# A change to a kernel

A Trainium2 kernel in raw Bass. Each change is traced through the code before it is run; then its result is given, and at the end why.

## The inputs

From the reference program:

~~~python
kernel_name = 'mk_adj_resnorm_d2_adj_r2_2d7a57'
~~~

The reference program's inputs, by name, type and shape:

~~~text
x: float32 [128, 64, 512]
adj: float32 [64, 64]
L0_gnn_bias: float32 [512]
L1_gnn_W_lang: float32 [512, 512]
L1_gnn_W_grav: float32 [512, 512]
L1_gnn_W_V: float32 [512, 512]
L1_gnn_W_O: float32 [512, 512]
L1_gnn_gate_logit: float32 []
L1_gnn_log_sigma: float32 []
~~~

## The kernel

This version passes the check below. Parts that the changes do not touch are left out, as marked.

~~~python
from contextlib import ExitStack
import concourse.bass as bass
from concourse import mybir
F32 = mybir.dt.float32
F16 = mybir.dt.float16
BF16 = mybir.dt.bfloat16
ALU = mybir.AluOpType
ACT = mybir.ActivationFunctionType
X_AXIS = mybir.AxisListType.X
P = 128
EPS_LN = 1e-5
EPS_DEG = 1e-8
EPS_NORM_SQ = 1e-16
TINY = 1e-30
FP16_NORM = 2048.0
# ... lines 16 to 22 stand in the diff
    def next(self):
        return Group(self.half + self.parity, 1 - self.parity)
    def prev(self):
        return Group(self.half - 1 + self.parity, 1 - self.parity)
    def count(self, per_group, n):
        return self.half * (2 * per_group) + (per_group * self.parity + n)
def resnorm_graph_kernel(nc, x, adj, bias, w_lang, w_grav, w_v, w_o, gate, log_sigma, out):
    B, N, D = x.shape
    DC = D // P
    GB = 8
# ... lines 33 to 45 left out
    with ctx:
        def sb(name, shape, dt=F32):
            return ctx.enter_context(nc.sbuf_tensor(name, shape, dt))
# ... lines 49 to 96 left out
        w_raw = {n: sb(f"w_raw_{n}", [P, DC, D]) for n in ("lang", "grav")}
        w_raw["v"] = uv[:, :, :, :].bitcast(F32).rearrange("p a b c -> p (a b c)").rearrange("p (c d) -> p c d", c=DC)
        w_raw["o"] = o
        wo_t = sb("wo_t", [P, DC, D])
        l_f32 = {"lang": sb("l_lang_f32", [P, NBLK * P]), "grav": sb("l_grav_f32", [P, NBLK * P])}
        m_f32 = sb("m_f32", [P, DC, D])
        square = [t[:, :, :, :, :].bitcast(F32).rearrange("p c b s n -> p (c b s n)") for t in (p_hi, p_lo)]
        l_hi = {s: sb(f"l_{s}_hi", [P, NBLK, P], F16) for s in ("lang", "grav")}
        l_lo = {s: sb(f"l_{s}_lo", [P, NBLK, P], F16) for s in ("lang", "grav")}
        m_hi = sb("m_hi", [P, DC, D], F16)
        m_lo = sb("m_lo", [P, DC, D], F16)
        ident = sb("ident", [P, P])
# ... lines 109 to 120 left out
        wbase = sb("wbase", [P, 1])
        wscale = sb("wscale", [P, 1])
        ones16 = sb("ones16", [P, P], BF16)
        xssq = sb("xssq", [P, PAIRS])
        xsum = sb("xsum", [P, 1], BF16)
        xbase = sb("xbase", [P, 1])
        xscale = sb("xscale", [P, 1])
        xback = sb("xback", [P, 1])
        xinv = [sb(f"xinv{i}", [P, 1]) for i in range(2)]
        not_eye = sb("not_eye", [P, N])
        mask = sb("mask", [P, N])
        bias_b = sb("bias_b", [P, D])
        gate_b = sb("gate_b", [P, 1])
# ... lines 134 to 141 left out
        minus_half = sb("minus_half", [P, GB])
# ... lines 143 to 154 left out
        front = [bank(f"front{i}") for i in range(2)]
# ... lines 156 to 159 left out
        ku_bank = [ps_k, *front, ps_t]
        last_ku_bank = [ps_k, *front, proj[0]]
        weight_bank = [*proj, ps_t]
        v_loaded = sem("v_loaded")
        w_rows_loaded = {n: [sem(f"w_{n}{e}_loaded") for e in range(DC)] for n in ("lang", "grav")}
# ... lines 165 to 172 left out
        l_copied = sem("l_copied")
        g_copied = sem("g_copied")
        m_copied = sem("m_copied")
        wot_done = sem("wot_done")
        wot_copied = sem("wot_copied")
# ... lines 178 to 189 left out
        xsum_ready = sem("xsum_ready")
        xnorm_done = sem("xnorm_done")
        xbase_ready = sem("xbase_ready")
        xscale_ready = sem("xscale_ready")
        xback_ready = sem("xback_ready")
        xinv_ready = sem("xinv_ready")
        xscaled_ready = sem("xscaled_ready")
# ... lines 197 to 203 left out
        y_ready = sem("y_ready")
# ... lines 205 to 249 left out
        o_moved = sem("o_moved")
# ... lines 251 to 256 left out
        L, GR = slice(0, N), slice(N, P)
# ... lines 258 to 331 left out
        def _(pe):
# ... lines 333 to 341 left out
            def mix(g, a, first=False):
                passes = ((wmix, x_in[0]),) if first else ((wmix_hi, x_hi), (wmix_lo, x_hi), (wmix_hi, x_lo))
                for n, (w, x_part) in enumerate(passes):
                    for q in range(2):
                        half = slice(q * N, (q + 1) * N)
                        for side in range(2):
                            mm = pe.matmul(front[q][side * N:(side + 1) * N, :], w[half, :], x_part[half, 2 * a + side, :],
                                           start=(n == 0), stop=(n == len(passes) - 1))
                mm.then_inc(l0_done, 1)
            def x_norm(g):
                pe.matmul(ps_v[:, XN:XN + 1], ones16[:, :], xsum[:, :], start=True, stop=True).then_inc(xnorm_done, 1)
            def project(g, j, first, attended=None, mixed=None):
# ... lines 354 to 367 left out
                for n, (k, a, b) in enumerate(passes):
                    if attended and n == len(passes) - 1:
                        attend_waits(*attended)
                    if mixed and n == len(passes) - 1:
                        mix_waits(mixed, 1)
                    mm = pe.matmul(proj[j % 3][:, :], a[s][:, blk(k, c), :], b[g.parity][:, k, :],
                                   start=(n == 0), stop=(n == len(passes) - 1))
                mm.then_inc(proj_done, 1)
            def values(g, p, first=False):
# ... lines 377 to 383 left out
                for n, (k, a, b) in enumerate(passes):
                    if first and p == 0 and n % 3 == 0:
                        pe.wait_ge(wt_lo, 2 + k + 1)
                    for q in range(2):
                        rows = (p // 2 * 2 + q) * P + p % 2 * N
                        mm = pe.matmul(proj[j % 3][q * N:(q + 1) * N, :], a[g.parity][:, k, rows:rows + N], b[:, k, :],
                                       start=(n == 0), stop=(n == len(passes) - 1))
                mm.then_inc(proj_done, 1)
            def gram(g, first):
                pe.wait_ge(phi_ready, g.count(8, 8))
                pe.wait_ge(plo_ready, g.count(8, 8))
                if not first:
                    pe.wait_ge(sum_ready, g.prev().count(4, 4))
                passes = [(c, a, t) for c in range(DC)
                          for a, t in ((p_hi, ht_hi), (p_hi, ht_lo), (p_lo, ht_hi))]
                for b in range(GB):
                    for n, (c, a, t) in enumerate(passes):
                        mm = pe.matmul(ps_t[:, b * N:(b + 1) * N],
                                       a[:, c, b, :, :].rearrange("p s n -> p (s n)"),
                                       t[g.parity][:, c, b * N:(b + 1) * N],
# ... lines 404 to 412 stand in the diff
                    pe.wait_ge(ktlo_ready, g.prev().count(1, 1))
                pe.matmul(ps_v[:, :], w_spread[:, :], r_sb[:, :],
                          start=True, stop=True, skip_group_check=True).then_inc(spread_done, 1)
            def symmetrise(g, mixed=None):
                pe.wait_ge(t_ready, g.count(1, 1))
                for b in range(GB):
                    if mixed and b == GB - 1:
                        mix_waits(mixed, 0)
                    pe.matmul(ps_t[L, b * N:(b + 1) * N], t_sb[:, b * N:(b + 1) * N],
                              eye_l[:, :], start=False, stop=True, skip_group_check=True)
                    mm = pe.matmul(ps_v[GR, b * N:(b + 1) * N], r_sb[:, b * N:(b + 1) * N],
                                   eye_g[:, :], start=False, stop=True, skip_group_check=True)
                mm.then_inc(sym_done, 1)
            def last_kernel_t(g):
                pe.wait_ge(ks_ready, g.count(1, 1))
                for b in (0, 2, 1, 3, 4, 6, 5, 7):
                    p, q = b // 4 * 2 + b % 2, b // 2 % 2
# ... lines 430 to 439 stand in the diff
                        mm = pe.matmul(ps_v[q * N:(q + 1) * N, p * N:(p + 1) * N],
                                       part[:, b * N:(b + 1) * N], eye2_16[:, :],
                                       start=(n == 0 and b in (0, 2)), stop=(n == 1), skip_group_check=True)
                mm.then_inc(kt_done, 1)
            def attend_waits(g, a, nxt):
# ... lines 445 to 447 left out
                if nxt:
                    pe.wait_ge(y_ready, nxt.count(4, 3 + a))
            def attend(g, a, banks, on_residual=()):
                passes = ((kt_hi, u_hi), (kt_hi, u_lo), (kt_lo, u_hi))
                for n, (kt, u) in enumerate(passes):
                    for q in range(2):
                        half = slice(q * N, (q + 1) * N)
                        for side in range(2):
                            mm = pe.matmul(banks[2 * a + q][side * N:(side + 1) * N, :], kt[half, 2 * a + side, :],
                                           u[half, 2 * a + side, :], start=(n == 0 and 2 * a + q not in on_residual),
                                           stop=(n == len(passes) - 1))
                mm.then_inc(ku_done, 1)
            def last_residual(g, p):
                if p == 0:
                    pe.wait_ge(last_ready, 2)
                if p < 2:
                    pe.wait_ge(sum_ready, g.prev().count(4, (1, 2)[p]))
                elif p == 2:
                    pe.wait_ge(sum_ready, g.prev().count(4, 3))
                pe.matmul(last_ku_bank[p][:, :], ident_ku[:, :], h[g.parity][:, p, :], start=True, stop=False)
# ... lines 468 to 472 left out
                    attend(g, a, last_ku_bank, on_residual=(0, 1, 2))
            def iteration(g, has_prev, has_next, has_split, has_square):
                first = not has_prev
# ... lines 476 to 501 stand in the diff
                project(g, 6, first, (before, 1, nxt) if has_prev else None)
                if has_prev:
                    attend(before, 1, ku_bank)
                project(g, 7, first)
# ... lines 506 to 509 left out
                elif has_next:
                    values(g, 0)
                    gram(g, first)
# ... lines 513 to 520 stand in the diff
                    last_residual(g, 1)
                    gram(g, first)
                    values(g, 0)
                    values(g, 1)
                    spread(g, first, None)
                    symmetrise(g)
                    values(g, 2)
                    values(g, 3)
                    last_residual(g, 2)
            def gram_of(s):
# ... lines 531 to 536 stand in the diff
                            mm.then_inc(gw_done, 1)
            pe.wait_ge(dve_const, 1)
            keep_warm(WARM_START)
            gram_of("lang")
            pe.wait_ge(dve_const, 7)
# ... lines 542 to 562 stand in the diff
            for k in range(DC):
                pe.wait_ge(g_copied, k + 1)
                for v in range(DC):
                    mm = pe.matmul(weight_bank[k][:, :], w_raw["v"][:, v, k * P:(k + 1) * P],
                                   wo_t[:, v, :], start=(v == 0), stop=(v == DC - 1))
                mm.then_inc(gw_done, 1)
                if k == 0:
                    pe.wait_ge(sq_summed, 2)
                    pe.matmul(ps_k[:, 0:2], ones[:, :], ssq[:, 0:2], start=True, stop=True).then_inc(norm_done, 1)
                    pe.wait_ge(xsum_ready, 1)
                    x_norm(Group(0, 1))
            run(pe, iteration, back)
        @block.scalar
        def _(act):
            def x_squares(g, p, first=False):
                act.wait_ge(x_loaded[g.parity], g.half * 32 + 32)
                if p == 0 and not first:
                    act.wait_ge(xsum_ready, g.prev().count(1, 0))
                act.activation(x_square[:, p, :], x_in[g.parity][:, p, :], ACT.Square,
                               accum_out=xssq[:, p:p + 1]).then_inc(xssq_ready, 1)
            def x_scaled(g, p):
                act.wait_ge(xscale_ready, g.prev().count(1, 1))
                act.activation(x_in[g.parity][:, p, :], x_in[g.parity][:, p, :], ACT.Copy,
                               scale=xscale[:, 0:1]).then_inc(xscaled_ready, 1)
            def x_high(g, p):
                act.wait_ge(l0_done, g.prev().count(2, p // 2 + 1))
                act.wait_ge(xscaled_ready, g.prev().count(4, p + 1))
                act.activation(x_hi[:, p, :], x_in[g.parity][:, p, :], ACT.Copy).then_inc(xhi_ready, 1)
            def h_high(g, p):
                act.wait_ge(h_ready, g.count(4, p + 1))
                act.activation(h_hi[:, p, :], h[g.parity][:, p, :], ACT.Copy).then_inc(hhi_ready, 1)
            def p_high(g, j, first):
                if j == 0 and not first:
                    act.wait_ge(gram_done, g.prev().count(1, 1))
                act.wait_ge(proj_done, g.count(12, j + 1))
                act.activation(p_hi[:, j % 4, :, j // 4, :], by_batch(proj[j % 3]),
                               ACT.Copy).then_inc(phi_ready, 1)
            def u_high(g, p):
                act.wait_ge(proj_done, g.count(12, 9 + p))
                act.activation(u_hi[:, p, :], proj[(8 + p) % 3][:, :], ACT.Copy).then_inc(uhi_ready, 1)
            def t_copy(g, first):
                act.wait_ge(gram_done, g.count(1, 1))
                if not first:
                    act.wait_ge(sim_ready, g.prev().count(1, 1))
                act.activation(t_sb[:, :], ps_t[:, :], ACT.Copy).then_inc(t_ready, 1)
# ... lines 608 to 610 left out
            def exponent(g, first=False):
# ... lines 612 to 614 left out
                act.activation(e_sb[GR, :], ps_v[GR, :], ACT.Exp, scale=cexp[GR, 0:1]).then_inc(exp_ready, 1)
            def ks_high(g):
                act.wait_ge(ks_ready, g.count(1, 1))
                act.activation(ks_hi[:, :], ks_sb[:, :], ACT.Copy).then_inc(kshi_ready, 1)
            def kt_high(g):
                act.wait_ge(kt_done, g.count(1, 1))
                act.activation(kt_hi[:, :, :], ps_v[:, 0:PAIRS * N].rearrange("p (a n) -> p a n", a=PAIRS),
                               ACT.Copy).then_inc(kthi_ready, 1)
            def last_normalise(g, p):
                act.wait_ge(o_moved, g.prev().count(16, 32))
                act.wait_ge(nmr2_ready, g.count(1, 1 + p // 2))
                act.activation(o[:, p, :], last_ku_bank[p][:, :], ACT.Identity, scale=rstd2[:, p:p + 1],
                               bias=nmr2[:, p:p + 1]).then_inc(out_ready, 1)
            def normalise(g, p):
                act.wait_ge(nmr2_ready, g.count(1, 1))
                act.activation(o[:, p, :], o[:, p, :], ACT.Identity, scale=rstd2[:, p:p + 1],
                               bias=nmr2[:, p:p + 1]).then_inc(out_ready, 1)
            def m_high(half):
                act.wait_ge(scale_ready, 3)
                ks = slice(2 * half, 2 * half + 2)
                act.activation(m_hi[:, ks, :], m_f32[:, ks, :], ACT.Copy, scale=up[:, 2:3]).then_inc(wt_hi, 1)
# ... lines 636 to 639 left out
            def iteration(g, has_prev, has_next, has_split, has_square):
                first = not has_prev
# ... lines 642 to 707 stand in the diff
                    normalise(before, 0)
                    rectify(g)
# ... lines 710 to 712 left out
                    u_high(g, 2)
                    normalise(before, 3)
                    u_high(g, 3)
            for k in range(DC):
                act.wait_ge(gw_done, k + 1)
                if k:
                    act.activation(l_f32["lang"][:, blk(k, 0) * P:blk(k, k) * P], weight_bank[k][:, 0:k * P], ACT.Copy)
                act.activation(l_f32["lang"][:, blk(k, k) * P:(blk(k, k) + 1) * P],
                               weight_bank[k][:, k * P:(k + 1) * P], ACT.Copy, scale=0.5).then_inc(l_copied, 1)
            act.wait_ge(l_copied, DC)
            act.activation(square[0][:, 0:NBLK * P], l_f32["lang"][:, :], ACT.Square,
                           accum_out=ssq[:, 0:1]).then_inc(sq_summed, 1)
            act.wait_ge(wmix_ready, 1)
# ... lines 726 to 732 stand in the diff
            act.activation(gexp[:, :], gate_b[:, :], ACT.Exp, scale=-1.0).then_inc(act_const, 1)
            act.activation(sexp[:, :], lsig_b[:, :], ACT.Exp, scale=-2.0).then_inc(act_const, 1)
            for p in range(PAIRS):
                x_squares(Group(0, 1), p, first=True)
            act.wait_ge(g_copied, DC)
            act.activation(square[1][:, 0:NBLK * P], l_f32["grav"][:, :], ACT.Square,
                           accum_out=ssq[:, 1:2]).then_inc(sq_summed, 1)
            for s_n, s in enumerate(("lang", "grav")):
                act.wait_ge(scale_ready, 1)
                act.activation(l_hi[s][:, :, :].rearrange("p a b -> p (a b)"), l_f32[s][:, :], ACT.Copy,
                               scale=up[:, s_n:s_n + 1]).then_inc(wt_hi, 1)
            for p in range(PAIRS):
                x_scaled(Group(0, 1), p)
                x_high(Group(0, 1), p)
            act.wait_ge(sq_summed, 2)
            for k in range(DC):
                act.wait_ge(m_copied, k + 1)
                act.activation(square[0][:, k * D:(k + 1) * D], m_f32[:, k, :], ACT.Square,
# ... lines 751 to 754 left out
        def _(dve):
            def first_bias(g, p):
                dve.wait_ge(l0_done, g.count(2, p // 2 + 1))
                dve.tensor_tensor(y[:, MIXED[p], :], front[p % 2][:, :], bias_b[:, :], ALU.add).then_inc(y_ready, 1)
            def add_bias(g, p):
                dve.wait_ge(xinv_ready, g.prev().count(1, 1))
                dve.wait_ge(l0_done, g.count(2, p // 2 + 1))
                dve.scalar_tensor_tensor(out=y[:, MIXED[p], :], in0=front[p % 2][:, :], scalar=xinv[g.parity][:, 0:1],
                                         in1=bias_b[:, :], op0=ALU.mult, op1=ALU.add).then_inc(y_ready, 1)
            def x_sum(g):
                dve.wait_ge(xssq_ready, g.prev().count(4, 4))
                with nc.allow_low_precision(reason="sets a scale only, which is divided out again"):
                    dve.reduce_sum(xsum[:, :], xssq[:, :], X_AXIS).then_inc(xsum_ready, 1)
            def x_base(g):
                dve.wait_ge(xnorm_done, g.prev().count(1, 1))
                dve.tensor_scalar(xbase[:, :], ps_v[:, XN:XN + 1], X_TINY, X_NORM ** -2,
                                  ALU.max, ALU.mult).then_inc(xbase_ready, 1)
            def x_inverse(g):
                dve.wait_ge(xback_ready, g.prev().count(1, 1))
                dve.reciprocal(xinv[g.parity][:, :], xback[:, :]).then_inc(xinv_ready, 1)
            def row_stats(g, p):
                dve.wait_ge(y_ready, g.count(4, p + 1))
                dve.bn_stats(stats1[:, MIXED[p], :], y[:, MIXED[p], :]).then_inc(stats1_ready, 1)
# ... lines 778 to 780 left out
            def norm_rows(g, p, readers=None):
                dve.wait_ge(rstd1_ready, g.count(1, 1))
                if readers:
                    dve.wait_ge(sum_ready, readers.count(4, p + 1))
                dve.tensor_scalar(h[g.parity][:, p, :], y[:, p, :], mv1[:, p, 0:1], rstd1[:, p:p + 1],
                                  ALU.subtract, ALU.mult).then_inc(h_ready, 1)
# ... lines 787 to 790 left out
            def u_low(g, p):
                dve.wait_ge(uhi_ready, g.count(4, p + 1))
                dve.tensor_tensor(u_lo[:, p, :], proj[(8 + p) % 3][:, :], u_hi[:, p, :],
                                  ALU.subtract).then_inc(ulo_ready, 1)
            def kt_low(g):
                dve.wait_ge(kthi_ready, g.count(1, 1))
                dve.tensor_tensor(kt_lo[:, :, :], ps_v[:, 0:PAIRS * N].rearrange("p (a n) -> p a n", a=PAIRS),
                                  kt_hi[:, :, :], ALU.subtract).then_inc(ktlo_ready, 1)
            def p_low(g, j):
                dve.wait_ge(phi_ready, g.count(8, j + 1))
                dve.tensor_tensor(p_lo[:, j % 4, :, j // 4, :], by_batch(proj[j % 3]),
                                  p_hi[:, j % 4, :, j // 4, :], ALU.subtract).then_inc(plo_ready, 1)
# ... lines 803 to 819 left out
            def gravities(g):
                dve.wait_ge(exp_ready, g.count(1, 1))
                dve.scalar_tensor_tensor(out=by_batch(a_sb, N, P), in0=by_batch(e_sb, N, P), scalar=1.0,
                                         in1=over_batches(mask, N, P), op0=ALU.min,
                                         op1=ALU.mult).then_inc(grav_ready, 1)
# ... lines 825 to 828 left out
            def scaled_sums(g):
                dve.wait_ge(deg_ready, g.count(5, 1))
                dve.wait_ge(rr_ready, g.count(1, 1))
                dve.tensor_tensor(degr[:, :], deg[:, :], rr[:, :], ALU.mult).then_inc(deg_ready, 1)
# ... lines 833 to 866 left out
            def m_scale():
                dve.wait_ge(norm_done, 2)
                dve.reduce_sum(ssq_all[:, 2:3], ps_k[:, 2:2 + DC], X_AXIS).then_inc(norm_copied, 1)
                dve.wait_ge(norm_copied, 2)
                dve.tensor_scalar(ssq_all[:, 2:3], ssq_all[:, 2:3], TINY, None, ALU.max).then_inc(norm_copied, 1)
                dve.wait_ge(norm_pow, 2)
                dve.tensor_scalar(up[:, 2:3], rnorm[:, 2:3], FP16_NORM, None, ALU.mult).then_inc(scale_ready, 1)
                dve.wait_ge(scale_ready, 3)
                dve.reciprocal(down[:, 2:3], up[:, 2:3]).then_inc(scale_ready, 1)
                dve.wait_ge(scale_ready, 4)
                dve.wait_ge(dve_const, 12)
                dve.tensor_scalar(kt_scale[:, :], wside[:, :], FP16_NORM, None, ALU.mult)
                dve.tensor_scalar(ku_scale[:, :], down[:, 2:3], 1.0 / FP16_NORM, None, ALU.mult)
                dve.tensor_scalar(ku_unit[:, :], up[:, 2:3], FP16_NORM, None, ALU.mult).then_inc(scale_ready, 1)
                dve.wait_ge(scale_ready, 5)
                dve.tensor_tensor(ku_unit_sq[:, :], ku_unit[:, :], ku_unit[:, :], ALU.mult).then_inc(scale_ready, 1)
                dve.tensor_scalar(ident_ku[:, :], ident[:, :], ku_unit[:, 0:1], None, ALU.mult).then_inc(last_ready, 1)
                dve.wait_ge(scale_ready, 6)
                dve.tensor_scalar(eps_last[:, :], eps_ln[:, :], ku_unit_sq[:, 0:1], None, ALU.mult).then_inc(last_ready, 1)
# ... lines 886 to 889 left out
            def back(g):
# ... lines 891 to 903 left out
                def moments(half):
                    dve.wait_ge(stats2_ready, g.count(4, 2 * half + 2))
                    dve.tensor_scalar(hold[:, :], stats2[:, 0, 0:1], 1.0, None, ALU.mult)
                    for p in (2 * half, 2 * half + 1):
                        dve.bn_aggr(mv2[:, p, :], stats2[:, p, :]).then_inc(mv2_ready, 1)
                def shift(half):
                    pairs = slice(2 * half, 2 * half + 2)
                    dve.wait_ge(rstd2_ready, g.count(1, 1 + half))
                    dve.scalar_tensor_tensor(out=nmr2[:, pairs], in0=mv2[:, pairs, 0], scalar=-1.0, in1=rstd2[:, pairs],
                                             op0=ALU.mult, op1=ALU.mult).then_inc(nmr2_ready, 1)
# ... lines 914 to 917 left out
                dve.wait_ge(o_moved, g.prev().count(16, 32))
                dve.wait_ge(ku_done, g.count(2, 2))
                dve.scalar_tensor_tensor(out=o[:, 3, :], in0=h[g.parity][:, 3, :], scalar=ku_unit[:, 0:1],
                                         in1=last_ku_bank[3][:, :], op0=ALU.mult, op1=ALU.add).then_inc(sum_ready, 1)
# ... lines 922 to 927 left out
                dve.tensor_scalar(o[:, 3, :], o[:, 3, :], rstd2[:, 3:4], nmr2[:, 3:4],
                                  ALU.mult, ALU.add).then_inc(out_ready_dve, 1)
            def iteration(g, has_prev, has_next, has_split, has_square):
                first = not has_prev
# ... lines 932 to 956 stand in the diff
                    row_stats(nxt, 1)
                if has_prev:
                    row_factors(before)
# ... lines 960 to 1036 stand in the diff
            dve.memset(ones[:, :], 1.0).then_inc(dve_const, 1)
            dve.memset(minus_half[:, :], -0.5).then_inc(half_ready, 1)
            dve.wait_ge(adj_loaded, 32)
            dve.tensor_tensor(adj_sq[:, :], adj2[:, :], adj2[:, :], ALU.mult).then_inc(dve_const, 1)
# ... lines 1041 to 1044 left out
            dve.tensor_scalar(not_eye[:, :], eye2[:, :], -1.0, 1.0, ALU.mult, ALU.add).then_inc(dve_const, 1)
            dve.wait_ge(dve_const, 4)
            dve.tensor_tensor(mask[:, :], adj2[:, :], not_eye[:, :], ALU.mult).then_inc(dve_const, 1)
            dve.tensor_copy(eye_l[:, :], ident[:, 0:N]).then_inc(dve_const, 1)
            dve.tensor_copy(eye_g[:, :], ident[:, N:P]).then_inc(dve_const, 1)
# ... lines 1050 to 1056 left out
            for p in range(PAIRS):
                row_stats(g0, p)
# ... lines 1059 to 1063 left out
            dve.tensor_scalar(wbase[:, :], ps_k[:, 8:9], X_TINY, W_NORM ** -2, ALU.max, ALU.mult).then_inc(wbase_ready, 1)
# ... lines 1065 to 1068 left out
            for k in range(DC):
                dve.wait_ge(gw_done, DC + k + 1)
                if k:
                    dve.tensor_copy(l_f32["grav"][:, blk(k, 0) * P:blk(k, k) * P], weight_bank[k][:, 0:k * P])
                dve.tensor_scalar(l_f32["grav"][:, blk(k, k) * P:(blk(k, k) + 1) * P],
                                  weight_bank[k][:, k * P:(k + 1) * P], 0.5, None, ALU.mult).then_inc(g_copied, 1)
# ... lines 1075 to 1080 left out
            dve.tensor_scalar(wside[GR, :], wgate[GR, :], -1.0, 1.0, ALU.mult, ALU.add).then_inc(dve_const, 1)
            def m_copy(k):
                dve.wait_ge(gw_done, 2 * DC + k + 1)
                dve.tensor_copy(m_f32[:, k, :], weight_bank[k][:, :]).then_inc(m_copied, 1)
            def weight_low(s_n):
                s = ("lang", "grav")[s_n]
                dve.wait_ge(wt_hi, s_n + 1)
                dve.scalar_tensor_tensor(out=l_lo[s][:, :, :].rearrange("p a b -> p (a b)"), in0=l_f32[s][:, :],
                                         scalar=up[:, s_n:s_n + 1],
                                         in1=l_hi[s][:, :, :].rearrange("p a b -> p (a b)"),
                                         op0=ALU.mult, op1=ALU.subtract).then_inc(wt_lo, 1)
            dve.wait_ge(wscale_ready, 1)
            dve.tensor_scalar(wmix_hi[:, :], wmix[:, :], wscale[:, 0:1], None, ALU.mult).then_inc(wmix_ready, 1)
            dve.wait_ge(wmix_ready, 2)
            dve.scalar_tensor_tensor(out=wmix_lo[:, :], in0=wmix[:, :], scalar=wscale[:, 0:1], in1=wmix_hi[:, :],
                                     op0=ALU.mult, op1=ALU.subtract).then_inc(wmix_ready, 1)
            x_sum(Group(0, 1))
# ... lines 1098 to 1101 left out
            dve.tensor_scalar(up[:, 0:2], rnorm[:, 0:2], FP16_NORM, None, ALU.mult).then_inc(scale_ready, 1)
            x_base(Group(0, 1))
# ... lines 1104 to 1106 left out
            dve.tensor_tensor(cexp[:, :], sexp[:, :], down[:, 1:2], ALU.mult).then_inc(factors_ready, 1)
            dve.tensor_scalar(eps_nsq[:, :], up[:, 0:1], EPS_NORM_SQ, TINY, ALU.mult, ALU.max).then_inc(factors_ready, 1)
# ... lines 1109 to 1113 left out
            x_inverse(Group(0, 1))
            m_copy(3)
            run(dve, iteration, back)
        @block.gpsimd
        def _(pool):
            def inverse_std(g, mv_ready, mv, ve_ready, ve, rstd_ready, rstd, between=None):
# ... lines 1120 to 1126 stand in the diff
                pool.wait_ge(xbase_ready, g.prev().count(1, 1))
                pool.tensor_tensor(xscale[:, :], xbase[:, :], minus_half[:, 0:1], ALU.pow).then_inc(xscale_ready, 1)
            def x_back(g):
                pool.wait_ge(xscale_ready, g.prev().count(1, 1))
                pool.tensor_tensor(xback[:, :], xscale[:, :], wscale[:, :], ALU.mult).then_inc(xback_ready, 1)
            def x_low(g, p):
                pool.wait_ge(xhi_ready, g.prev().count(4, p + 1))
                pool.tensor_tensor(x_lo[:, p, :], x_in[g.parity][:, p, :], x_hi[:, p, :],
                                   ALU.subtract).then_inc(xlo_ready, 1)
            def h_low(g, p):
                pool.wait_ge(hhi_ready, g.count(4, p + 1))
                pool.tensor_tensor(h_lo[:, p, :], h[g.parity][:, p, :], h_hi[:, p, :],
                                   ALU.subtract).then_inc(hlo_ready_pool, 1)
            def ln1(g, between=None):
                inverse_std(g, mv1_ready, mv1, ve1_ready, ve1, rstd1_ready, rstd1, between)
            def ln2(g):
                inverse_std(g, mv2_ready, mv2, ve2_ready, ve2, rstd2_ready, rstd2)
            def last_ln2(g):
                pool.wait_ge(last_ready, 2)
                for half in range(2):
# ... lines 1147 to 1150 left out
                    pool.tensor_tensor(rstd2[:, pairs], ve2[:, pairs], minus_half[:, pairs],
                                       ALU.pow).then_inc(rstd2_ready, 1)
            def t_diagonal(g):
                pool.wait_ge(t_ready, g.count(1, 1))
                pool.tensor_tensor(by_batch(t_diag), by_batch(t_sb), over_batches(eye2),
                                   ALU.mult).then_inc(tdiag_ready, 1)
            def inverse_norm(g):
# ... lines 1158 to 1180 stand in the diff
                    x_low(split, 2)
                    x_low(split, 3)
            pool.memset(ident[:, :], 0.0).then_inc(pool_const, 1)
            pool.wait_ge(pool_const, 1)
            pool.affine_select(out=ident[:, :], in_=ident[:, :], compare_op=ALU.not_equal, fill=1.0, base=0,
                               pattern=[[-1, P]], channel_multiplier=1).then_inc(pool_const, 1)
            pool.wait_ge(pool_const, 2)
            pool.tensor_copy(eye2[L, :], ident[L, 0:N]).then_inc(pool_const, 1)
            pool.wait_ge(pool_const, 3)
            pool.tensor_copy(eye2[GR, :], ident[GR, N:P]).then_inc(pool_const, 1)
# ... lines 1191 to 1195 left out
            ln1(Group(0, 0))
            pool.wait_ge(wbase_ready, 1)
            pool.tensor_tensor(wscale[:, :], wbase[:, :], minus_half[:, 0:1], ALU.pow).then_inc(wscale_ready, 1)
            pool.wait_ge(norm_copied, 1)
            pool.tensor_tensor(rnorm[:, 0:2], ssq_all[:, 0:2], minus_half[:, 0:2], ALU.pow).then_inc(norm_pow, 1)
            pool.wait_ge(wscale_ready, 1)
            x_scale(Group(0, 1))
            x_back(Group(0, 1))
            for p in range(PAIRS):
                x_low(Group(0, 1), p)
# ... lines 1206 to 1223 left out
~~~

## The check

Each version is built for the chip and then run in the instruction-level simulator with its race detector on. The run must end, and the outputs must be finite and agree with the reference within bounds. A version can fail by a data race, a semaphore race, a deadlock, NaN or inf, wrong values, a read of memory that it has not written, or a refusal by the build. The simulator fills memory that was never written with NaN and refuses most reads of bytes that still belong to an earlier tile.

## Change 1, to the kernel above

~~~diff
--- before.py
+++ after.py
@@ -16,7 +16,7 @@
 X_NORM = 32768.0
 W_NORM = 32768.0
 X_TINY = 1e-20
-WARM_START = 5
+WARM_START = 10
 class Group:
     def __init__(self, half, parity):
         self.half, self.parity = half, parity
@@ -404,9 +404,9 @@
                                        start=(b == 0 and n == 0), stop=(n == len(passes) - 1),
                                        skip_group_check=True)
                 mm.then_inc(gram_done, 1)
-            def spread(g, first, split):
-                if split:
-                    pe.wait_ge(xbase_ready, split.prev().count(1, 1))
+            def spread(g, first, third):
+                if third:
+                    pe.wait_ge(xbase_ready, third.prev().count(1, 1))
                 pe.wait_ge(shifted_ready, g.count(1, 1))
                 pe.wait_ge(r_ready, g.count(1, 1))
                 if not first:
@@ -430,10 +430,8 @@
                     mm = pe.matmul(ps_v[q * N:(q + 1) * N, p * N:(p + 1) * N],
                                    ks_sb[:, b * N:(b + 1) * N], eye2[:, :], start=True, stop=True)
                 mm.then_inc(kt_done, 1)
-            def kernel_t(g, split):
+            def kernel_t(g):
                 pe.wait_ge(kslo_ready, g.count(1, 1))
-                if split:
-                    x_norm(split)
                 for n, part in enumerate((ks_hi, ks_lo)):
                     for b in (0, 2, 1, 3, 4, 6, 5, 7):
                         p, q = b // 4 * 2 + b % 2, b // 2 % 2
@@ -476,26 +474,28 @@
                 before = g.prev() if has_prev else None
                 nxt = g.next() if has_next else None
                 split = nxt.next() if has_split else None
+                third = split.next() if has_square else None
                 if has_next:
                     if first:
                         mix_waits(nxt, 0)
                     mix(nxt, 0)
+                project(g, 0, first)
                 if first:
                     pe.wait_ge(sq_summed, 2 + DC)
                     pe.wait_ge(norm_copied, 1)
                     pe.matmul(ps_k[:, 2:2 + DC], ones[:, :], ssq[:, 2:2 + DC], start=True, stop=True).then_inc(norm_done, 1)
-                project(g, 0, first)
-                project(g, 1, first)
+                project(g, 1, first, mixed=nxt)
+                if has_next:
+                    mix(nxt, 1)
                 project(g, 2, first)
-                project(g, 3, first, mixed=nxt)
-                if has_next:
-                    mix(nxt, 1)
+                project(g, 3, first)
                 project(g, 4, first)
                 if first:
                     pe.wait_ge(xsum_ready, 2)
+                    pe.wait_ge(xbase_ready, 1)
                     x_norm(split)
                 else:
-                    kernel_t(before, split)
+                    kernel_t(before)
                 project(g, 5, first, (before, 0, nxt) if has_prev else None)
                 if has_prev:
                     attend(before, 0, ku_bank)
@@ -513,8 +513,13 @@
                     values(g, 1)
                 if has_next:
                     values(g, 2)
+                    if has_square:
+                        pe.wait_ge(xsum_ready, third.prev().count(1, 1))
+                        if first:
+                            pe.wait_ge(xbase_ready, 2)
+                        x_norm(third)
                     values(g, 3)
-                    spread(g, first, split)
+                    spread(g, first, third)
                     symmetrise(g, split)
                 else:
                     last_residual(g, 0)
@@ -531,6 +536,8 @@
                 for e in range(DC):
                     pe.wait_ge(w_rows_loaded[s][e], 16)
                     for k in range(DC):
+                        if s == "grav" and e == 0:
+                            pe.wait_ge(wot_copied, k + 1)
                         mm = pe.matmul(weight_bank[k][:, 0:(k + 1) * P], w_raw[s][:, e, k * P:(k + 1) * P],
                                        w_raw[s][:, e, 0:(k + 1) * P], start=(e == 0), stop=(e == DC - 1))
                         if e == DC - 1:
@@ -542,21 +549,17 @@
             pe.matmul(ps_v[L, 0:N], mask[:, :], eye_l[:, :], start=True, stop=True).then_inc(mask_turned, 1)
             pe.wait_ge(x_loaded[0], 32)
             mix(Group(0, 0), 0, first=True)
+            pe.wait_ge(o_moved, 16)
+            for c in range(DC):
+                pe.wait_ge(l_copied, c + 1)
+                for e in range(DC):
+                    mm = pe.transpose(weight_bank[c][:, e * P:(e + 1) * P],
+                                      w_raw["o"][:, e, c * P:(c + 1) * P], ident[:, :])
+                mm.then_inc(wot_done, 1)
             pe.wait_ge(wssq_ready, 1)
             pe.matmul(ps_k[:, 8:9], ones[:, :], wssq[:, :], start=True, stop=True).then_inc(wnorm_done, 1)
             pe.wait_ge(y_ready, 2)
             mix(Group(0, 0), 1, first=True)
-            pe.wait_ge(o_moved, 16)
-            for c in range(DC):
-                if c >= 2:
-                    pe.wait_ge(wot_copied, c - 1)
-                else:
-                    pe.wait_ge(y_ready, c + 3)
-                for e in range(DC):
-                    mm = pe.transpose(front[c % 2][:, e * P:(e + 1) * P],
-                                      w_raw["o"][:, e, c * P:(c + 1) * P], ident[:, :])
-                mm.then_inc(wot_done, 1)
-            pe.wait_ge(l_copied, DC)
             gram_of("grav")
             pe.wait_ge(wot_copied, DC)
             pe.wait_ge(v_loaded, 16)
@@ -642,66 +645,74 @@
                 before = g.prev() if has_prev else None
                 nxt = g.next() if has_next else None
                 split = nxt.next() if has_split else None
-                square = split.next() if has_square else None
-                if first:
-                    m_high(0)
+                third = split.next() if has_square else None
                 p_high(g, 0, first)
                 if first:
                     x_squares(split, 0)
-                    m_high(1)
+                    x_squares(split, 1)
+                elif has_split:
+                    x_scaled(split, 0)
+                    x_scaled(split, 1)
                 p_high(g, 1, first)
-                if first:
-                    x_squares(split, 1)
-                p_high(g, 2, first)
                 if first:
                     x_squares(split, 2)
                     x_squares(split, 3)
+                elif has_split:
+                    x_scaled(split, 2)
+                p_high(g, 2, first)
+                if first:
+                    m_high(0)
                 if has_prev:
                     ks_high(before)
+                    if has_split:
+                        x_high(split, 0)
                 p_high(g, 3, first)
                 if has_prev:
+                    if has_split:
+                        x_high(split, 1)
                     kt_high(before)
+                if first:
+                    m_high(1)
                 p_high(g, 4, first)
+                if first:
+                    for p in range(3):
+                        x_scaled(split, p)
                 p_high(g, 5, first)
-                if has_split:
-                    x_scaled(split, 0)
-                    x_scaled(split, 1)
-                p_high(g, 6, first)
-                p_high(g, 7, first)
-                if has_split:
+                if first:
                     x_high(split, 0)
                     x_high(split, 1)
+                p_high(g, 6, first)
+                if has_square:
+                    x_squares(third, 0)
+                p_high(g, 7, first)
+                if has_square:
+                    x_squares(third, 1)
                 if has_next:
                     h_high(nxt, 0)
+                if has_square:
+                    x_squares(third, 2)
+                if has_next:
                     h_high(nxt, 1)
+                if has_square:
+                    x_squares(third, 3)
+                t_copy(g, first)
+                if has_next:
                     u_high(g, 0)
                     h_high(nxt, 2)
-                t_copy(g, first)
-                if has_next:
+                    if has_split:
+                        x_high(split, 2)
+                    u_high(g, 1)
                     h_high(nxt, 3)
-                    if has_split:
-                        x_scaled(split, 2)
-                    u_high(g, 1)
-                    if has_square:
-                        x_squares(square, 0)
-                        x_squares(square, 1)
                     u_high(g, 2)
                     if has_split:
                         x_scaled(split, 3)
-                    if has_square:
-                        x_squares(square, 2)
+                        x_high(split, 3)
                     u_high(g, 3)
-                    if has_split:
-                        x_high(split, 2)
-                    if has_square:
-                        x_squares(square, 3)
                     rectify(g)
                     exponent(g, first)
                     if has_prev:
                         for p in range(PAIRS):
                             normalise(before, p)
-                    if has_split:
-                        x_high(split, 3)
                 else:
                     u_high(g, 0)
                     u_high(g, 1)
@@ -726,7 +737,7 @@
             act.activation(wmix_square[:, :], wmix[:, :], ACT.Square, accum_out=wssq[:, 0:1]).then_inc(wssq_ready, 1)
             for c in range(DC):
                 act.wait_ge(wot_done, c + 1)
-                act.activation(wo_t[:, c, :], front[c % 2][:, :], ACT.Copy).then_inc(wot_copied, 1)
+                act.activation(wo_t[:, c, :], weight_bank[c][:, :], ACT.Copy).then_inc(wot_copied, 1)
             for p in range(PAIRS):
                 h_high(Group(0, 0), p)
             act.wait_ge(small_loaded, 32)
@@ -932,25 +943,26 @@
                 before = g.prev() if has_prev else None
                 nxt = g.next() if has_next else None
                 split = nxt.next() if has_split else None
+                third = split.next() if has_square else None
+                if has_prev:
+                    gravities(before)
                 if has_next:
                     add_bias(nxt, 0)
-                if has_split and not first:
-                    x_sum(split)
-                if has_prev:
-                    gravities(before)
+                if has_prev:
                     u_low(before, 3)
                     row_sums(before)
                 if has_next:
+                    add_bias(nxt, 1)
+                if has_prev:
+                    scaled_sums(before)
+                if has_next:
                     row_stats(nxt, 0)
-                if has_prev:
-                    scaled_sums(before)
-                if has_next:
-                    add_bias(nxt, 1)
-                if first:
-                    m_scale()
                 if has_prev:
                     clamped_sums(before)
                 p_low(g, 0)
+                if first:
+                    m_scale()
+                    x_sum(split)
                 if has_prev:
                     inverse_sums(before)
                 if has_next:
@@ -960,77 +972,84 @@
                 p_low(g, 1)
                 if has_prev:
                     scale_rows(before)
+                if has_next:
+                    add_bias(nxt, 2)
                 p_low(g, 2)
-                if first:
-                    x_sum(split)
-                if has_next:
-                    add_bias(nxt, 2)
                 if has_prev:
                     rows_low(before)
                 if has_next:
+                    row_stats(nxt, 2)
+                p_low(g, 3)
+                if has_next:
                     add_bias(nxt, 3)
-                    row_stats(nxt, 2)
+                if has_prev:
+                    kt_low(before)
+                if first:
+                    x_base(split)
+                if has_next:
                     row_stats(nxt, 3)
-                if has_prev:
-                    kt_low(before)
-                if has_split:
-                    x_base(split)
-                if has_next:
                     dve.wait_ge(stats1_ready, nxt.count(4, 4))
-                p_low(g, 3)
+                p_low(g, 4)
                 if has_next:
                     row_moments(nxt)
-                p_low(g, 4)
                 if has_prev:
                     residual(before, 0, False)
                     residual(before, 1, False)
                 p_low(g, 5)
                 if has_prev:
                     residual(before, 2, False)
+                p_low(g, 6)
+                if has_prev:
                     residual(before, 3, False)
-                p_low(g, 6)
                 p_low(g, 7)
                 if has_next:
                     norm_rows(nxt, 0, before)
+                    norm_rows(nxt, 1, before)
+                    norm_rows(nxt, 2, before)
                 if first:
                     for k in range(DC):
                         m_low(k)
-                if has_next:
-                    norm_rows(nxt, 1, before)
+                    x_inverse(split)
                 if has_prev:
                     out_stats(before, 0)
                 if has_next:
-                    norm_rows(nxt, 2, before)
                     h_low(nxt, 0)
+                    norm_rows(nxt, 3, before)
                 if has_prev:
                     out_stats(before, 1)
                 if has_next:
-                    norm_rows(nxt, 3, before)
                     h_low(nxt, 1)
                 if has_prev:
                     out_stats(before, 2)
-                if has_next:
-                    u_low(g, 0)
-                else:
+                if not has_next:
                     dve.wait_ge(t_ready, g.count(1, 1))
                     dve.tensor_tensor(by_batch(t_diag), by_batch(t_sb), over_batches(eye2),
                                       ALU.mult).then_inc(tdiag_ready, 1)
                 diagonals(g)
                 squared_norms(g)
+                if has_next:
+                    u_low(g, 0)
+                if has_square:
+                    x_sum(third)
                 shifted(g)
+                if has_next:
+                    u_low(g, 1)
                 if has_prev:
                     out_stats(before, 3)
+                if has_square:
+                    x_base(third)
                 if not has_next:
                     out_moments(before)
                     u_low(g, 0)
                 diagonal_matrices(g)
                 if has_prev and has_next:
                     out_moments(before)
-                u_low(g, 1)
-                if has_split:
-                    x_inverse(split)
+                if has_square:
+                    x_inverse(third)
                 if has_next:
                     u_low(g, 2)
+                else:
+                    u_low(g, 1)
                 if has_prev:
                     out_shift(before)
                 similarities(g)
@@ -1120,7 +1139,7 @@
                 pool.wait_ge(mv_ready, g.count(4, 4))
                 pool.tensor_tensor(ve[:, :], mv[:, :, 1], eps_ln[:, :], ALU.add).then_inc(ve_ready, 1)
                 if between:
-                    x_scale(between)
+                    x_low(between, 1)
                 pool.wait_ge(ve_ready, g.count(1, 1))
                 pool.tensor_tensor(rstd[:, :], ve[:, :], minus_half[:, 0:PAIRS], ALU.pow).then_inc(rstd_ready, 1)
             def x_scale(g):
@@ -1158,23 +1177,34 @@
                 pool.wait_ge(nsq_ready, g.count(1, 1))
                 pool.tensor_tensor(rr[L, :], nsq[L, :], minus_half[L, :], ALU.pow).then_inc(rr_ready, 1)
             def iteration(g, has_prev, has_next, has_split, has_square):
-                if not has_prev:
+                first = not has_prev
+                if first:
                     pool.wait_ge(norm_copied, 3)
                     pool.tensor_tensor(rnorm[:, 2:3], ssq_all[:, 2:3], minus_half[:, 2:3], ALU.pow).then_inc(norm_pow, 1)
                 before = g.prev() if has_prev else None
                 nxt = g.next() if has_next else None
                 split = g.next().next() if has_split else None
-                if has_next:
-                    ln1(nxt, split)
-                if has_split:
+                third = split.next() if has_square else None
+                if first:
+                    x_scale(split)
+                    x_back(split)
+                    ln1(nxt)
                     x_low(split, 0)
                     x_low(split, 1)
-                    x_back(split)
-                if has_next:
+                else:
+                    if has_split:
+                        x_low(split, 0)
+                    if has_next:
+                        ln1(nxt, split)
+                if has_next:
+                    t_diagonal(g)
                     h_low(nxt, 2)
-                    t_diagonal(g)
+                inverse_norm(g)
+                if has_next:
                     h_low(nxt, 3)
-                inverse_norm(g)
+                if has_square:
+                    x_scale(third)
+                    x_back(third)
                 if has_prev:
                     ln2(before)
                 if has_split:
~~~

### Trace

1. The diff, in order.
 - WARM_START goes from 5 to 10.
 - `spread` waits on `third` rather than `split`, and `kernel_t` loses its `x_norm`.
 - PE iteration: `mix(nxt, 1)` moves after `project(g, 1)` and the `ps_k` norm matmul moves after `project(g, 0)`. `x_norm(third)`, which writes column XN of `ps_v`, now sits between `values(g, 2)` and `values(g, 3)`.
 - PE preamble: the wo transposes move from `front` to `weight_bank` with `l_copied` waits, and `gram_of("grav")` gains `wot_copied` waits.
 - ACT iteration: `x_squares(third)` moves before `t_copy`. `x_scaled(split, 0..2)` and `x_high` move earlier, while `x_scaled(split, 3)` stays after `u_high(g, 2)`. The wo copies read `weight_bank`.
 - DVE iteration: `x_sum`, `x_base` and `x_inverse` run for `third` (and for `split` on the first trip).
 - Pool iteration: `x_scale` and `x_back` run for `third` (for `split` on the first trip), and `ln1`'s `between` becomes `x_low(between, 1)`.

2. Counting. With index i = 2*half + parity, `count(k, n)` is k*i + n. For group j, `j.prev().count(1, 1)` is j. In trip 0, nxt = 1, split = 2 and third = 3. The preamble serves group 1, trip 0 serves groups 2 and 3 of the norm chain, and trip i serves group i+3. Each chain semaphore therefore rises by one per group, with no gap.

3. Transposes in `weight_bank`. Does a transpose overwrite a lang gram still being read? `pe.wait_ge(l_copied, c + 1)` comes first, and its increment rides on the ACT copy of the diagonal block, the last read of that bank. Does grav overwrite a transpose not yet copied? `pe.wait_ge(wot_copied, k + 1)` at e == 0 guards each bank. ACT reaches the wo copies after `wmix_square`, whose `wssq_ready` PE awaits only after issuing all transposes, so no cycle is visible. Closed.

4. Column XN of `ps_v`. On trip 0, `x_norm(split)` waits `xsum_ready` 2 and `xbase_ready` 1, and `x_norm(third)` waits 3 and 2, so each earlier value has been read. On trip 1, `x_norm` of group 4 follows `spread` of trip 0, which waited `xbase_ready` 3. Does `x_norm(third)` meet `kt_low(before)` reading the same bank? `x_sum(third)` follows `kt_low` on DVE, whose queue the Trainium skill gives as strict FIFO, and `x_norm` waits for that sum. Closed.

5. `xssq` and the x tiles. `x_squares(3, 0)` waits `xsum_ready` >= 2, so the sum of group 2 has read `xssq`. `x_high(split, p)` waits `l0_done` >= 2(i+1) + p//2 + 1, so mix of nxt has read `x_hi`. `x_low` follows through `xhi_ready`. The loads into `x_in` and the memory behind `x_square` are in lines left out.

6. `xback` and `xinv`. Pool rewrites `xback` for group 3 after `xbase_ready` 3. On DVE, `x_base(3)` follows `x_inverse(2)`, the reader of the old `xback`. `xinv` has two slots, and on DVE `row_stats(nxt, p)`, ahead of `x_inverse(third)`, waits for the `y_ready` of every `add_bias(nxt)`. Closed.

7. `xscale` has a single slot: `xscale = sb("xscale", [P, 1])`. The writer is `pool.tensor_tensor(xscale[:, :], xbase[:, :], minus_half[:, 0:1], ALU.pow)`, behind only `xbase_ready`. Its readers are `x_back` on Pool and the four `x_scaled` on ACT. What holds `x_scale(third)` until `x_scaled(split, 3)` has read the split's scale?
 - Trip 0, ACT order: `x_scaled(2, 0..2)`, ..., `x_squares(3, 0..3)`, `t_copy`, `u_high(0, 0)`, `h_high(1, 2)`, `x_high(2, 2)`, `u_high(0, 1)`, `h_high(1, 3)`, `u_high(0, 2)`, then `x_scaled(2, 3)`.
 - Pool writes after `xbase_ready` >= 3. `x_base(3)` on DVE waits `xnorm_done` >= 3, and ahead of it in the queue stands `u_low(g, 1)`, which needs ACT only as far as `u_high(0, 1)`.
 - `x_norm(3)` on PE waits `xsum_ready` >= 3, and `x_sum(3)` waits `xssq_ready` 12, which is `x_squares(3, 3)`, earlier on ACT than `x_scaled(2, 3)`.
 - Pool's own earlier entries are `h_low(nxt, 3)`, which needs `h_high(1, 3)`, and `inverse_norm(g)`, which needs `nsq_ready`. Both need only ACT work ahead of `u_high(0, 2)`.

8. Could another edge close it? The increments ACT makes from `x_scaled(2, 3)` onward are `xscaled_ready`, `xhi_ready` for p = 3, `uhi_ready` 4 and those of `rectify` and `exponent`. Their printed waiters come later: `x_high(2, 3)` on ACT, `x_low(split, 3)` at the end of Pool's trip, and DVE's last u_low and attention work after `x_base(third)`. `values(g, 2)` on PE precedes `u_high(g, 2)`, so its hidden waits cannot name a later ACT result. No path leads from the read to the write.

9. Was the pair ordered before? There `x_scaled(split, 3)` preceded `x_squares(square, 2)` and `x_squares(square, 3)` on ACT, and the sum of those squares led to the next `x_scale`. That edge went with the move of all four squares ahead of the scaling. The preamble pair still has it: `x_squares(2, *)` follows `x_scaled(1, 3)` on ACT.

10. Middle trip 1: `x_scale` of group 4 against `x_scaled(3, 3)`, with the same queue order and the same gap. Trips without `third` have no writer. The new `xscale_ready` value also satisfies the older, smaller wait, so nothing stops ACT from scaling pair 3 with the wrong group's factor.

11. Remaining places. On the first trip `m_scale` follows `p_low(g, 0)`, and its chain needs only `norm_done` 2 and Pool's power, both reachable. `m_high` sits after `p_high(g, 2)` on ACT, ahead of the m use in values. No cycle shows.

12. Weighing. The only fault found is the unordered Pool write of `xscale` against the ACT read in `x_scaled(split, 3)`. It is present from trip 0 and missing on every schedule. Wrong values would need the write to win in time, whereas the missing order is itself reportable. The forecast is a data race on `xscale`.

Verdict before the run: it fails with a data race (chance of passing: 8 in 100).

### Result

The version failed with a data race.

~~~text
RaceCondition: Single-core race (core 0)
WRITE(xscale) without proper synchronization with prior op READ(xscale) which is Activation instruction #71, but this WRITE is only synchronized with Activation instructions through #69.
Prior Instruction I-2937 : ACT Activation wait:S[xscale_ready]>=2 out=[dt.float32@x_in0_set+1536:[[2048, 128], [1, 512]]] in=[dt.float32@x_in0_set+1536:[[2048, 128], [1, 512]], 0, dt.float32@xscale_set:[[1, 128], [1, 1]], 0] func=ActivationFunctionType.Copy  update:S[xscaled_ready]++1
Current Instruction I-4448 :  PL TensorTensor wait:S[xbase_ready]>=3 out=[dt.float32@xscale_set:[[1, 128], [1, 1]]] in=[dt.float32@xbase_set:[[1, 128], [1, 1]], dt.float32@minus_half_set:[[8, 128], [1, 1]]] op=AluOpType.pow  update:S[xscale_ready]++1
~~~

## Why change 1 failed

Another version passed the same check. Against the failing version:

~~~diff
--- before.py
+++ after.py
@@ -124,7 +124,7 @@
         xssq = sb("xssq", [P, PAIRS])
         xsum = sb("xsum", [P, 1], BF16)
         xbase = sb("xbase", [P, 1])
-        xscale = sb("xscale", [P, 1])
+        xscale = [sb(f"xscale{i}", [P, 1]) for i in range(2)]
         xback = sb("xback", [P, 1])
         xinv = [sb(f"xinv{i}", [P, 1]) for i in range(2)]
         not_eye = sb("not_eye", [P, N])
@@ -586,7 +586,7 @@
             def x_scaled(g, p):
                 act.wait_ge(xscale_ready, g.prev().count(1, 1))
                 act.activation(x_in[g.parity][:, p, :], x_in[g.parity][:, p, :], ACT.Copy,
-                               scale=xscale[:, 0:1]).then_inc(xscaled_ready, 1)
+                               scale=xscale[g.parity][:, 0:1]).then_inc(xscaled_ready, 1)
             def x_high(g, p):
                 act.wait_ge(l0_done, g.prev().count(2, p // 2 + 1))
                 act.wait_ge(xscaled_ready, g.prev().count(4, p + 1))
@@ -1144,10 +1144,10 @@
                 pool.tensor_tensor(rstd[:, :], ve[:, :], minus_half[:, 0:PAIRS], ALU.pow).then_inc(rstd_ready, 1)
             def x_scale(g):
                 pool.wait_ge(xbase_ready, g.prev().count(1, 1))
-                pool.tensor_tensor(xscale[:, :], xbase[:, :], minus_half[:, 0:1], ALU.pow).then_inc(xscale_ready, 1)
+                pool.tensor_tensor(xscale[g.parity][:, :], xbase[:, :], minus_half[:, 0:1], ALU.pow).then_inc(xscale_ready, 1)
             def x_back(g):
                 pool.wait_ge(xscale_ready, g.prev().count(1, 1))
-                pool.tensor_tensor(xback[:, :], xscale[:, :], wscale[:, :], ALU.mult).then_inc(xback_ready, 1)
+                pool.tensor_tensor(xback[:, :], xscale[g.parity][:, :], wscale[:, :], ALU.mult).then_inc(xback_ready, 1)
             def x_low(g, p):
                 pool.wait_ge(xhi_ready, g.prev().count(4, p + 1))
                 pool.tensor_tensor(x_lo[:, p, :], x_in[g.parity][:, p, :], x_hi[:, p, :],
~~~

The failing pair is Pool's `x_scale(third)` writing `xscale` against ACT's `x_scaled(split, 3)` reading it. The message names both: the read waits `xscale_ready` >= 2 and writes `x_in0` at offset 1536 = 3 × 512, so group 2, pair 3; the write waits `xbase_ready` >= 3, so group 3.

The change moved the last two `x_squares(third, p)` ahead of `x_scaled(split, 3)` on ACT, where the first two already stood, so all four now precede it. The write depends on `x_base`, `x_norm`, `x_sum` and those squares, so its chain ends before the read. The message puts the read at #71 and the write's knowledge at #69, likely `h_high(nxt, 3)`, which Pool's `h_low(nxt, 3)` waits for.

In the passing kernel before the change, `x_scaled(split, 3)` stood ahead of `x_squares(square, 2)` and `x_squares(square, 3)`, so the sum implied that the read was done.

The repair makes `xscale` two buffers indexed by `g.parity`. This cures it: group 3 writes slot 1 while group 2 reads slot 0, and group 4's write to slot 0 needs squares that ACT issues a trip after `x_scaled(2, 3)`.

The deciding rule is the Trainium skill's overview: engines synchronise only through semaphores, and unsynced access to one memory is a real hazard. A chip could scale pair 3 by the wrong group's factor (not run).

The trace in hindsight. Steps 7 to 9 decided it: the single slot, the lack of any path from `x_scaled(2, 3)` to the write, and the old edge through the last two squares. The message confirms group 2, pair 3 against the write at `xbase_ready` 3. Step 9 is loose in its last words on the old edge: of the four squares only pairs 2 and 3 crossed `x_scaled(split, 3)`. The trip-1 pair in step 10 follows from the code, but the message names only the first pair. Steps 3, 5 and 11 touch lines left out (`o_moved`, the x loads and `x_square`, the rest of the m chain). The repaired version, which keeps those changes, passes the check, so these doubts close for the simulator.

To carry over. When a software pipeline is started a stage earlier, check each single-slot scalar such as `xscale` for its last reader of the previous group: an edge that ran implicitly through later work on the reader's queue disappears when that work moves ahead of the read.
